# A change to a kernel

A Trainium2 kernel in raw Bass. Each change is traced through the code before it is run; then its result is given, and at the end why.

## The inputs

From the reference program:

~~~python
kernel_name = 'mk_adj_resnorm_d4_adj_r2_9ef161'
~~~

The reference program's inputs, by name, type and shape:

~~~text
x: float32 [64, 128, 384]
adj: float32 [64, 128, 128]
L0_gnn_W_left: float32 [384, 384]
L0_gnn_b_left: float32 [384]
L0_gnn_W_self: float32 [384, 384]
L0_gnn_b_self: float32 [384]
L0_gnn_W_right: float32 [384, 384]
L0_gnn_b_right: float32 [384]
L0_gnn_gamma: float32 [384]
L0_gnn_beta: float32 [384]
L1_gnn_Wq: float32 [384, 384]
L1_gnn_Wk: float32 [384, 384]
L1_gnn_Wv: float32 [384, 384]
L1_gnn_bv: float32 [384]
L1_gnn_Wo: float32 [384, 384]
L1_gnn_bo: float32 [384]
L2_gnn_W_left: float32 [2, 384, 384]
L2_gnn_W_right: float32 [2, 384, 384]
L2_gnn_W_lin: float32 [2, 384, 384]
L2_gnn_b_lin: float32 [2, 384]
L2_gnn_ln_a: float32 [2, 384]
L2_gnn_ln_b: float32 [2, 384]
L3_gnn_Wl: float32 [2, 384, 384]
L3_gnn_bl: float32 [2, 384]
L3_gnn_Ws: float32 [2, 384, 384]
L3_gnn_bs: float32 [2, 384]
L3_gnn_Wr: float32 [2, 384, 384]
L3_gnn_br: float32 [2, 384]
L3_gnn_ln_w: float32 [2, 384]
L3_gnn_ln_b: float32 [2, 384]
~~~

## The kernel

This version passes the check below. Parts that the changes do not touch are left out, as marked.

~~~python
import concourse.bass as bass
from concourse import mybir
from contextlib import ExitStack
G, N, D = 64, 128, 384
KT = D // 128
U = 4
HEADS, HEAD = 12, 32
HV = HEAD + 1
NB = 13
LO_ROW = 32
NG = 11
fp32 = mybir.dt.float32
# ... lines 13 to 15 left out
AX = mybir.AxisListType
SCALARS = [-0.5, 0.5, 1e-12, 1e-5, float(D) / (D - 1)]
INV_SQRT, SQRT, EPS_INNER, EPS_OUTER, UNBIASED = range(5)
LAST = (G - U) // 2
def is_live(K, c):
    return not isinstance(K, int) or 0 <= 2 * K + c < G
def steps(eng, body, tail, head=1):
    for c in range(-head, 2 * U):
        body(0, c)
    with eng.Fori(U, LAST - U // 2 + 1, U // 2) as K:
        for c in range(U):
            body(K, c)
    for c in range(U + tail):
        body(LAST, c)
# ... lines 30 to 32 left out
        core = Core(nc, ctx, x_in, adj_in, w_in, bias_in, gain_in)
        digcn(core, 0, x_in, x_in, scratch[0], bias=0, gain=0, closing=True)
        attention(core, 1, scratch[0], scratch[1])
        exp_gnn(core, 2, scratch[1], None, scratch[2], gain=2, bias=5)
        exp_gnn(core, 3, scratch[2], scratch[1], scratch[3], gain=4, bias=6)
        digcn(core, 4, scratch[3], None, scratch[4], bias=7, gain=6, closing=False)
        digcn(core, 5, scratch[4], scratch[3], out, bias=10, gain=8, closing=True)
WEIGHTS = [(0, 3), (3, 4), (7, 3), (10, 3), (13, 3), (16, 3)]
class Core:
# ... lines 42 to 44 left out
        self.ident = self.sb("ident", [128, 128])
# ... lines 46 to 48 left out
        self.ones = self.sb("ones", [128, 128], fp32r)
        self.scalars = self.sb("scalars", [128, len(SCALARS)])
        self.bias = self.sb("bias", [128, NB, D], fp32r)
        self.gain = self.sb("gain", [128, NG, D])
# ... lines 53 to 55 left out
        self.banks = [ctx.enter_context(nc.psum_tensor(f"bank{i}", [128, 512], fp32)) for i in range(8)]
    def scalar(self, k):
        return self.scalars[:, k:k + 1]
    def sb(self, name, shape, dt=fp32):
        return self.ctx.enter_context(self.nc.sbuf_tensor(name, shape, dt))
    def sem(self, name):
        if name not in self.sems:
            self.sems[name] = self.ctx.enter_context(self.nc.semaphore(name))
        return self.sems[name]
    def load_weights(self, sp, n):
        first, count = WEIGHTS[n]
# ... lines 67 to 117 left out
    for rows in (FIRST, OTHERS):
# ... lines 119 to 125 left out
        self.core, self.n, self.used = core, n, set()
# ... lines 127 to 131 left out
    def sem(self, name):
        self.base(name)
        return self.core.sem(name)
    def upto(self, name, K, c, per=1, extra=0):
        if isinstance(K, int):
            c = min(c, G - 1 - 2 * K)
        count = K * (2 * per) + (self.base(name) + c + 1) * per + extra
        return max(count, 0) if isinstance(K, int) else count
    def pairs(self, name, K, c, per=1, extra=0):
        if isinstance(K, int):
            c = min(c, G - 1 - 2 * K)
        count = K * per + (self.base(name) // 2 + c // 2 + 1) * per + extra
        return max(count, 0) if isinstance(K, int) else count
    def moved(self, name, K, c, slots, per):
        count = K * (2 * per // slots) + (self.base(f"{name}{c % slots}") // slots + c // slots + 1) * per
        return max(count, 0) if isinstance(K, int) else count
def mm3(pe, out, lhs, rhs, first, last):
    pe.matmul(out, lhs[0], rhs[0], start=first, stop=False)
    pe.matmul(out, lhs[0], rhs[1], start=False, stop=False)
    return pe.matmul(out, lhs[1], rhs[0], start=False, stop=last)
def tile_of(dram, K, c):
    if isinstance(K, int):
        return dram[2 * K + c]
    return dram[bass.ds(K * 2 + c, 1)].rearrange("a p d -> (a p) d")
def digcn(core, n, x_src, res_src, dst, bias, gain, closing):
    nc = core.nc
    ph = Phase(core, n)
    S, T, B = ph.sem, ph.upto, ph.moved
    temper = float(D) ** -0.5
    wh, wl = core.w_hi[:, n % 2], core.w_lo[:, n % 2]
    bT, bS, bL, bR, bH, bE, bC = (core.banks[i] for i in range(7))
    with ExitStack() as lc:
        sb = lambda name, shape, dt=fp32: lc.enter_context(nc.sbuf_tensor(f"{name}_{n}", shape, dt))
        x = sb("x", [128, U, D])
        res = sb("res", [128, U, D]) if closing else None
        adj = sb("adj", [128, U, N])
# ... lines 168 to 175 left out
        eT = sb("eT", [128, 2, N])
# ... lines 177 to 183 left out
        MX, NM, ES, DS, RS, RI, DG = range(7)
        ST, AG, VE, RSTD, NMR = 8, 14, 16, 17, 18
        ST2, AG2, VE2, RSTD2, NMR2 = 20, 26, 28, 29, 30
        def col(c, i, w=1):
            return sm[:, c % 2, i:i + w]
        with nc.Block() as block:
# ... lines 190 to 194 left out
                def body(K, c):
                    if is_live(K, c - 4):
                        sp.wait_ge(S(event), T(event, K, c - 4))
                        sp.dma_start(tile_of(dst, K, c - 4), result[:, c % 2]).then_inc(S(f"stored{c % 2}"), 16)
                    if is_live(K, c + 3):
                        sp.wait_ge(S("xT_ps"), T("xT_ps", K, c + 3 - U))
                        sl = (c + 3) % U
                        sp.dma_start(x[:, sl], tile_of(x_src, K, c + 3)).then_inc(S(f"loaded{sl}"), 16)
                    if is_live(K, c + 2):
                        sp.wait_ge(S("delta"), T("delta", K, c + 2 - U))
                        sl = (c + 2) % U
                        sp.dma_start(adj[:, sl], tile_of(core.adj_in, K, c + 2)).then_inc(S(f"adjacency{sl}"), 16)
                    if isinstance(K, int) and K == 0 and c == 0:
                        if n == 0:
                            sp.dma_start(core.gain[:, :, :], core.gain_in.unsqueeze(0).to_broadcast([128, NG, D]))\
                                .then_inc(core.sem("gain_loaded"), 16)
                        if n + 1 < len(WEIGHTS):
                            core.load_weights(sp, n + 1)
                    if closing and is_live(K, c + 1):
                        sp.wait_ge(S("y"), T("y", K, c + 1 - U))
                        sl = (c + 1) % U
                        sp.dma_start(res[:, sl], tile_of(res_src, K, c + 1)).then_inc(S(f"residual{sl}"), 16)
# ... lines 217 to 226 left out
                        pe.wait_ge(core.sem("ones"), 1)
# ... lines 228 to 271 left out
            def _(act):
                if n == 0:
                    setup_scalar(core, act, bias_raw)
                def body(K, c):
# ... lines 276 to 284 left out
                    if is_live(K, c - 2):
                        act.wait_ge(S("nmr"), T("nmr", K, c - 2))
                        act.activation(t[:, (c - 2) % 2], z[:, (c - 2) % 2], ACT.Identity, bias=col(c - 2, NMR),
                                       scale=col(c - 2, RSTD)).then_inc(S("t"), 1)
# ... lines 289 to 298 left out
                    if is_live(K, c - 3) and closing:
                        act.wait_ge(S("nmr2"), T("nmr2", K, c - 3))
                        act.wait_ge(S(f"stored{(c - 5) % 2}"), B("stored", K, c - 5, 2, 16))
                        act.activation(o[:, (c - 3) % 2], y[:, (c - 3) % 2], ACT.Identity, bias=col(c - 3, NMR2),
                                       scale=col(c - 3, RSTD2)).then_inc(S("o"), 1)
# ... lines 304 to 310 left out
            def _(pool):
                if n == 0:
                    setup_gpsimd(core, pool)
                def body(K, c):
# ... lines 315 to 322 left out
                        pool.tensor_tensor(col(c - 3, VE2), col(c - 3, AG2 + 1), core.scalar(EPS_OUTER), ALU.add).then_inc(S("veps2"), 1)
                        pool.wait_ge(S("veps2"), T("veps2", K, c - 3))
                        pool.tensor_tensor(col(c - 3, RSTD2), col(c - 3, VE2), core.scalar(INV_SQRT), ALU.pow).then_inc(S("rstd2"), 1)
# ... lines 326 to 338 left out
            def _(dve):
                if n == 0:
                    setup_vector(core, dve, bias_raw)
                def body(K, c):
# ... lines 343 to 403 left out
                        dve.tensor_tensor(eT[:, 1], bE[:, 0:N], core.upper[:, :], ALU.mult).then_inc(S("eT"), 1)
                    if is_live(K, c):
                        dve.wait_ge(S("rinv"), T("rinv", K, c))
                        dve.tensor_tensor_reduce(out=dscr[:, :], in0=delta[:, c % 2], in1=core.ident[:, :],
                                                 scale=col(c, RI), scalar=0.0, op0=ALU.mult, op1=ALU.add,
                                                 accum_out=col(c, DG)).then_inc(S("diag"), 1)
# ... lines 410 to 422 left out
def exp_gnn(core, n, x_src, res_src, dst, gain, bias):
    nc = core.nc
    closing = res_src is not None
    ph = Phase(core, n)
    S, T, P2, B = ph.sem, ph.upto, ph.pairs, ph.moved
    temper = float(D) ** -0.5
    wh, wl = core.w_hi[:, n % 2], core.w_lo[:, n % 2]
    bG, (bT, bH, bU, bA, bC) = core.banks[0:3], core.banks[3:8]
    GP = 2 * KT
    with ExitStack() as lc:
        sb = lambda name, shape, dt=fp32: lc.enter_context(nc.sbuf_tensor(f"{name}_{n}", shape, dt))
        x = sb("x", [128, U, D])
        res = sb("res", [128, U, D]) if closing else None
        adj = sb("adj", [128, U, N])
# ... lines 437 to 445 left out
        eTs = [sb(f"eT{i}", [128, 2, N], fp32r) for i in "hl"]
# ... lines 447 to 450 left out
        ST, AG, RS, VE, SD, DEN, Q, NQ = 0, 6, 8, 9, 10, 11, 12, 13
        ST2, AG2, VE2, RSTD2, NMR2 = 16, 22, 24, 25, 26
        def col(c, i, w=1):
            return sm[:, c % 2, i:i + w]
        def xT_of(c):
            return [v[:, c // 2 % 2, :, c % 2] for v in xT]
        def tiles(bank):
            return bank[:, 0:D].rearrange("p (a b) -> p a b", a=KT)
        def chunk(v, j):
            return v[:, 2 * j:2 * j + 2].rearrange("p a b c -> p (a b c)")
        with nc.Block() as block:
            @block.sync
            def _(sp):
# ... lines 464 to 466 left out
                def body(K, c):
                    if is_live(K, c - 4):
                        sp.wait_ge(S(event), T(event, K, c - 4))
                        sp.dma_start(tile_of(dst, K, c - 4), result[:, c % 2]).then_inc(S(f"stored{c % 2}"), 16)
                    if is_live(K, c + 4):
                        sp.wait_ge(S("xT_ps"), T("xT_ps", K, c + 4 - U))
                        sl = (c + 4) % U
                        sp.dma_start(x[:, sl], tile_of(x_src, K, c + 4)).then_inc(S(f"loaded{sl}"), 16)
                    if is_live(K, c + 3):
                        sp.wait_ge(S("mask_r"), T("mask_r", K, c + 3 - U))
                        sp.wait_ge(S("adjT_ps"), T("adjT_ps", K, c + 3 - U))
                        sl = (c + 3) % U
                        sp.dma_start(adj[:, sl], tile_of(core.adj_in, K, c + 3)).then_inc(S(f"adjacency{sl}"), 16)
                    if closing and is_live(K, c + 1):
                        sp.wait_ge(S("y"), T("y", K, c + 1 - U))
                        sl = (c + 1) % U
                        sp.dma_start(res[:, sl], tile_of(res_src, K, c + 1)).then_inc(S(f"residual{sl}"), 16)
                steps(sp, body, 4, head=4)
                for i in range(2):
                    sp.wait_ge(S(f"stored{i}"), T(f"stored{i}", LAST, U - 1) * 8)
            @block.tensor
# ... lines 488 to 494 stand in the diff
                        cols = slice(k % KT * 128, (k % KT + 1) * 128)
                        for kt in range(KT):
                            last = mm3(pe, bG[j][:, k % 2 * 2 * N:(k % 2 + 1) * 2 * N],
                                       [wh[:, k // KT, kt, cols], wl[:, k // KT, kt, cols]],
                                       [v[:, c // 2 % 2, kt].rearrange("p a b -> p (a b)") for v in xT],
                                       kt == 0, kt == KT - 1)
                    last.then_inc(S("g_ps"), 1)
                def body(K, c):
                    if c % 2 == 0 and is_live(K, c):
                        pe.wait_ge(S("xT_lo"), T("xT_lo", K, c + 1))
                        pair_product(K, c, 0)
                    if is_live(K, c - 2):
# ... lines 507 to 513 left out
                    if c % 2 == 0 and is_live(K, c):
                        pair_product(K, c, 1)
                        pair_product(K, c, 2)
                    if is_live(K, c):
                        xh, xl = xT_of(c)
                        pe.wait_ge(S("h_lo"), T("h_lo", K, c - 1))
                        pe.matmul(bH[:, 0:D], core.ones[:, :], core.bias[:, bias], start=True, stop=False)
                        for kt in range(KT):
                            last = mm3(pe, bH[:, 0:D], [xh[:, kt], xl[:, kt]], [wh[:, 2, kt], wl[:, 2, kt]],
                                       False, kt == KT - 1)
                        last.then_inc(S("h_ps"), 1)
                        pe.wait_ge(S("g_lo"), P2("g_lo", K, c, per=KT))
                        pe.wait_ge(S("w"), T("w", K, c - 1))
                        for kt in range(KT):
                            last = mm3(pe, bU[:, 0:2 * N].rearrange("p (a b) -> p a b", a=2), [xh[:, kt], xl[:, kt]],
                                       [v[:, kt::KT, c % 2] for v in g], kt == 0, kt == KT - 1)
                        last.then_inc(S("u_ps"), 1)
                    if is_live(K, c + 1):
                        pe.wait_ge(S(f"adjacency{(c + 1) % U}"), B("adjacency", K, c + 1, U, 16))
                        pe.wait_ge(S("adjT"), T("adjT", K, c))
                        pe.transpose(bA[:, 0:N], adj[:, (c + 1) % U], core.ident[:, :]).then_inc(S("adjT_ps"), 1)
                    if is_live(K, c + 3):
                        pe.wait_ge(S(f"loaded{(c + 3) % U}"), B("loaded", K, c + 3, U, 16))
                        pe.wait_ge(S("xT_lo"), T("xT_lo", K, c + 2))
                        for kt in range(KT):
                            last = pe.transpose(bT[:, kt * N:(kt + 1) * N], x[:, (c + 3) % U, kt * 128:(kt + 1) * 128],
# ... lines 540 to 543 left out
            def _(act):
# ... lines 545 to 552 left out
                def body(K, c):
# ... lines 554 to 578 left out
                        act.activation(xT_of(c + 3)[0], tiles(bT), ACT.Copy).then_inc(S("xT_hi"), 1)
                    if is_live(K, c - 3) and closing:
                        act.wait_ge(S("nmr2"), T("nmr2", K, c - 3))
                        act.wait_ge(S(f"stored{(c - 5) % 2}"), B("stored", K, c - 5, 2, 16))
                        act.activation(o[:, (c - 3) % 2], y[:, (c - 3) % 2], ACT.Identity, bias=col(c - 3, NMR2),
                                       scale=col(c - 3, RSTD2)).then_inc(S("o"), 1)
                steps(act, body, 3, head=3)
            @block.gpsimd
            def _(pool):
                def body(K, c):
# ... lines 589 to 605 left out
                        pool.tensor_tensor(col(c - 3, VE2), col(c - 3, AG2 + 1), core.scalar(EPS_OUTER), ALU.add).then_inc(S("veps2"), 1)
                        pool.wait_ge(S("veps2"), T("veps2", K, c - 3))
                        pool.tensor_tensor(col(c - 3, RSTD2), col(c - 3, VE2), core.scalar(INV_SQRT), ALU.pow).then_inc(S("rstd2"), 1)
# ... lines 609 to 616 left out
            def _(dve):
                dve.memset(h[0][:, :, D:D + 2].bitcast(fp32), 1.0).then_inc(core.sem("ones_columns"), 1)
# ... lines 619 to 637 left out
                def body(K, c):
# ... lines 639 to 669 left out
                    if is_live(K, c - 3) and closing:
                        dve.wait_ge(S("y"), T("y", K, c - 3))
                        dve.bn_stats(col(c - 3, ST2, 6), y[:, (c - 3) % 2]).then_inc(S("bn2"), 1)
                    if c % 2 == 0 and is_live(K, c):
                        g_lo(K, c, 2)
                    if is_live(K, c - 3) and closing:
                        dve.wait_ge(S("bn2"), T("bn2", K, c - 3))
                    if is_live(K, c - 2):
                        dve.wait_ge(S("rsum"), T("rsum", K, c - 2))
                        dve.wait_ge(S("sigma"), T("sigma", K, c - 2))
                        dve.scalar_tensor_tensor(col(c, DEN), col(c, RS), 1e-3, col(c, SD), op0=ALU.mult, op1=ALU.add)\
                            .then_inc(S("den"), 1)
                    if is_live(K, c - 3) and closing:
                        dve.bn_aggr(col(c - 3, AG2, 2), col(c - 3, ST2, 6)).then_inc(S("agg2"), 1)
                    if is_live(K, c - 2):
                        dve.wait_ge(S("den"), T("den", K, c - 2))
                        dve.reciprocal(col(c, Q), col(c, DEN)).then_inc(S("q"), 1)
                        dve.wait_ge(S("q"), T("q", K, c - 2))
                        dve.scalar_tensor_tensor(col(c, NQ), col(c, AG), -1.0, col(c, Q), op0=ALU.mult, op1=ALU.mult)\
                            .then_inc(S("nq"), 1)
                    if is_live(K, c):
                        dve.wait_ge(S("h_hi"), T("h_hi", K, c))
                        dve.tensor_tensor(h[1][:, c % 2, 0:D], bH[:, 0:D], h[0][:, c % 2, 0:D].bitcast(fp32),
                                          ALU.subtract).then_inc(S("h_lo"), 1)
                    if is_live(K, c - 3) and closing:
                        dve.wait_ge(S("rstd2"), T("rstd2", K, c - 3))
                        dve.scalar_tensor_tensor(col(c - 3, NMR2), col(c - 3, AG2), -1.0, col(c - 3, RSTD2), op0=ALU.mult,
                                                 op1=ALU.mult).then_inc(S("nmr2"), 1)
                    if is_live(K, c + 3):
                        dve.wait_ge(S("xT_hi"), T("xT_hi", K, c + 3))
                        dve.tensor_tensor(xT_of(c + 3)[1], tiles(bT), xT_of(c + 3)[0].bitcast(fp32), ALU.subtract)\
                            .then_inc(S("xT_lo"), 1)
                steps(dve, body, 3, head=3)
# ... lines 703 to 732 stand in the diff
            return sm[:, c % 2, i:i + w]
        def xT_of(c):
# ... lines 735 to 744 stand in the diff
                core.load_weights(sp, n + 1)
                def body(K, c):
# ... lines 747 to 988 stand in the diff
    from concourse import mybir as _mybir
    from concourse.bass_utils import run_bass_kernel_spmd as _run
    i = {k: _np.ascontiguousarray(v) for k, v in inputs.items()}
    mats = [i["L0_gnn_W_left"].T, i["L0_gnn_W_self"].T, i["L0_gnn_W_right"].T,
            i["L1_gnn_Wq"].T, i["L1_gnn_Wk"].T, i["L1_gnn_Wv"].T, i["L1_gnn_Wo"].T]
    for l in range(2):
        mats += [i["L2_gnn_W_left"][l], i["L2_gnn_W_right"][l], i["L2_gnn_W_lin"][l].T]
    for l in range(2):
        mats += [i["L3_gnn_Wl"][l].T, i["L3_gnn_Ws"][l].T, i["L3_gnn_Wr"][l].T]
    w = _np.ascontiguousarray(_np.stack(mats).reshape(len(mats), KT, 128, D).transpose(0, 2, 1, 3))
    rows = [i["L0_gnn_b_left"], i["L0_gnn_b_self"], i["L0_gnn_b_right"], i["L1_gnn_bv"], i["L1_gnn_bo"],
            i["L2_gnn_b_lin"][0], i["L2_gnn_b_lin"][1]]
    for l in range(2):
        rows += [i["L3_gnn_bl"][l], i["L3_gnn_bs"][l], i["L3_gnn_br"][l]]
# ... lines 1003 to 1008 left out
    arrays = {"x": i["x"], "adj": i["adj"], "weights": w, "bias_rows": _np.stack(rows), "gain_rows": _np.stack(gains)}
# ... lines 1010 to 1016 left out
~~~

## The check

Each version is built for the chip and then run in the instruction-level simulator with its race detector on. The run must end, and the outputs must be finite and agree with the reference within bounds. A version can fail by a data race, a semaphore race, a deadlock, NaN or inf, wrong values, a read of memory that it has not written, or a refusal by the build. The simulator fills memory that was never written with NaN and refuses most reads of bytes that still belong to an earlier tile. The race detector takes semaphore waits and drains, with what follows from them, as order. Queue order serves between TensorE's matmuls and transposes, except in the row-tile case below; on another engine it does not order a compute instruction's write after an earlier compute instruction's read, whatever the distance. It also counts as data races, when nothing orders them, two engines on one PSUM bank and 32-partition quadrant, reads included; two matmuls from different row tiles of one tiling mode into one bank and quadrant; and two Pool instructions in which different Q7 cores both read or both write the same 16 partitions, the cores being counted from each operand's start partition. A wait on an engine's compute instruction covers its earlier compute instructions. Most reads of SBUF or PSUM bytes last written under another tensor's name are refused, padding included.

## Change 1, to the kernel above

~~~diff
--- before.py
+++ after.py
@@ -488,7 +488,7 @@
             def _(pe):
                 for m in range(3):
                     pe.wait_ge(core.sem(f"w_lo{m}"), core.uses(n, m))
-                pe.wait_ge(core.sem("ones_columns"), n)
+                pe.wait_ge(core.sem("ones_columns"), n - 1)
                 def pair_product(K, c, j):
                     pe.wait_ge(S("g_lo"), P2("g_lo", K, c - 2, per=KT, extra=j - 2))
                     for k in (2 * j, 2 * j + 1):
@@ -703,30 +703,31 @@
 def attention(core, n, src, dst):
     nc = core.nc
     ph = Phase(core, n)
-    S, T, P2, B = ph.sem, ph.upto, ph.pairs, ph.moved
+    S, T, B = ph.sem, ph.upto, ph.moved
     scale = float(D) ** -0.5
     R = 128 // HEAD
     wh, wl = core.w_hi[:, n % 2], core.w_lo[:, n % 2]
     banks = core.banks
-    bV, bT, bOT, bY, bO = banks[3:8]
-    QK = 2 * KT
+    eT_banks = banks[4:7]
+    bOT, bV, bT, bY = banks[4:8]
     with ExitStack() as lc:
         sb = lambda name, shape, dt=fp32: lc.enter_context(nc.sbuf_tensor(f"{name}_{n}", shape, dt))
         x = sb("x", [128, U, D])
-        res = sb("res", [128, U, D])
+        res = sb("res", [128, 2, D])
         adj = sb("adj", [128, U, N])
         xT = [sb(f"xT{i}", [128, 2, KT, 2, N], fp32r) for i in "hl"]
-        qk = sb("qk", [128, QK, 2, N])
-        v = sb("v", [128, U, HEADS, HV])
+        qk = sb("qk", [128, 2, 2 * KT, 2, N])
+        v = sb("v", [128, 2, D])
         a = sb("a", [128, HEADS, N])
-        e = sb("e", [128, HEADS, N])
+        e = sb("e", [128, 2, HEADS, N])
         eT = sb("eT", [128, HEADS, N])
-        att = sb("att", [128, KT, R, HEAD])
+        half = sb("half", [128, HEADS, N // 2])
+        quarter = sb("quarter", [128, HEADS, N // 4])
         oT = [sb(f"oT{i}", [128, KT, N], fp32r) for i in "hl"]
         y = sb("y", [128, 2, D])
         o = sb("o", [128, 2, D])
         hs = sb("hs", [128, 2, 6, HEADS])
-        MX, MN, NZ, KEEP, RI, RK = range(6)
+        NM, SUM, ES, RI, EX, RK = range(6)
         sm = sb("sm", [128, 2, 16])
         ST2, AG2, VE2, RSTD2, NMR2 = 0, 6, 8, 9, 10
         def col(c, i, w=1):
@@ -735,10 +736,11 @@
             return [t[:, c // 2 % 2, :, c % 2] for t in xT]
         def tiles(bank):
             return bank[:, 0:D].rearrange("p (a b) -> p a b", a=KT)
-        def chunk(j):
-            return qk[:, 2 * j:2 * j + 2].rearrange("p a b c -> p (a b c)")
-        def grouped(tile):
-            return tile.rearrange("p (r t) d -> p r t d", r=R)
+        def qk_blocks(c, first, count):
+            k = c % 2 * KT + first
+            return qk[:, c // 2 % 2, k:k + count].rearrange("p a b c -> p (a b c)")
+        def later(c):
+            return c + 1 - c % 2
         with nc.Block() as block:
             @block.sync
             def _(sp):
@@ -747,242 +749,230 @@
                     if is_live(K, c - 5):
                         sp.wait_ge(S("o"), T("o", K, c - 5))
                         sp.dma_start(tile_of(dst, K, c - 5), o[:, (c - 5) % 2]).then_inc(S(f"stored{(c - 5) % 2}"), 16)
-                    if is_live(K, c + 3):
-                        sp.wait_ge(S("xT_ps"), T("xT_ps", K, c + 3 - U))
-                        sl = (c + 3) % U
-                        sp.dma_start(x[:, sl], tile_of(src, K, c + 3)).then_inc(S(f"loaded{sl}"), 16)
+                    if is_live(K, c + 4):
+                        sp.wait_ge(S("xT_ps"), T("xT_ps", K, c + 4 - U))
+                        sl = (c + 4) % U
+                        sp.dma_start(x[:, sl], tile_of(src, K, c + 4)).then_inc(S(f"loaded{sl}"), 16)
                     if is_live(K, c + 2):
                         sp.wait_ge(S("a_parts"), T("a_parts", K, c + 2 - U, per=R))
                         sl = (c + 2) % U
                         sp.dma_start(adj[:, sl], tile_of(core.adj_in, K, c + 2)).then_inc(S(f"adjacency{sl}"), 16)
-                    if is_live(K, c):
-                        sp.wait_ge(S("y"), T("y", K, c - U))
-                        sl = c % U
-                        sp.dma_start(res[:, sl], tile_of(src, K, c)).then_inc(S(f"residual{sl}"), 16)
-                steps(sp, body, 5, head=3)
+                    if is_live(K, c - 1):
+                        sp.wait_ge(S("y"), T("y", K, c - 3))
+                        sl = (c - 1) % 2
+                        sp.dma_start(res[:, sl], tile_of(src, K, c - 1)).then_inc(S(f"resin{sl}"), 16)
+                steps(sp, body, 5, head=4)
                 for i in range(2):
                     sp.wait_ge(S(f"stored{i}"), T(f"stored{i}", LAST, U - 1) * 8)
             @block.tensor
             def _(pe):
                 for m in range(4):
                     pe.wait_ge(core.sem(f"w_lo{m}"), core.uses(n, m))
-                pe.wait_ge(core.sem("ones_columns"), n)
-                def pair_product(K, c, j):
-                    if j == 1:
-                        pe.wait_ge(S("oT_lo"), T("oT_lo", K, c - 3))
-                    if j == 2:
-                        pe.wait_ge(S("y"), T("y", K, c - 4))
-                    for k in (2 * j, 2 * j + 1):
-                        cols = slice(k % KT * 128, (k % KT + 1) * 128)
+                def scores(K, c):
+                    pe.wait_ge(S("qk"), T("qk", K, c + 1, per=2))
+                    pe.wait_ge(S("a_parts"), T("a_parts", K, c - 1, per=R))
+                    for ct in range(KT):
+                        for r in range(R):
+                            rows = slice(r * HEAD, (r + 1) * HEAD)
+                            last = pe.matmul(banks[r][:, ct * N:(ct + 1) * N], qk[rows, c // 2 % 2, ct, c % 2],
+                                             qk[rows, c // 2 % 2, KT + ct, c % 2], start=True, stop=True)
+                    last.then_inc(S("scores"), 1)
+                def output_product(K, c):
+                    pe.wait_ge(S("oT_lo"), T("oT_lo", K, c))
+                    pe.wait_ge(S("y"), T("y", K, c - 1))
+                    for kt in range(KT):
+                        last = mm3(pe, bY[:, 0:D], [t[:, kt] for t in oT], [wh[:, 3, kt], wl[:, 3, kt]],
+                                   kt == 0, kt == KT - 1)
+                    last.then_inc(S("y_ps"), 1)
+                def transpose_weights(K, c):
+                    for b in range(KT):
+                        pe.wait_ge(S("norm_parts"), T("norm_parts", K, c, per=R, extra=b - 2))
+                        if b == 0:
+                            pe.wait_ge(S("oT_lo"), T("oT_lo", K, c - 1))
+                        if b == 1:
+                            pe.wait_ge(S("v"), T("v", K, c))
+                        if b == 2:
+                            pe.wait_ge(S("xT_lo"), T("xT_lo", K, c + 4))
+                        for i in range(4):
+                            last = pe.transpose(eT_banks[b][:, i * N:(i + 1) * N], e[:, c % 2, 4 * b + i], core.ident[:, :])
+                        last.then_inc(S("eT_ps_parts"), 1)
+                def half_qk(K, c):
+                    pe.wait_ge(S("xT_lo"), T("xT_lo", K, later(c)))
+                    pe.wait_ge(S("qk"), T("qk", K, c - 1, per=2))
+                    for k in range(KT):
+                        if k != 1:
+                            pe.wait_ge(S("a_parts"), T("a_parts", K, c - 2, per=R, extra=-3 if k == 0 else -2))
+                        m, cols = c % 2, slice(k * 128, (k + 1) * 128)
                         for kt in range(KT):
-                            last = mm3(pe, banks[4 + j][:, k % 2 * 2 * N:(k % 2 + 1) * 2 * N],
-                                       [wh[:, k // KT, kt, cols], wl[:, k // KT, kt, cols]],
+                            last = mm3(pe, banks[k // 2][:, k % 2 * 2 * N:(k % 2 + 1) * 2 * N],
+                                       [wh[:, m, kt, cols], wl[:, m, kt, cols]],
                                        [t[:, c // 2 % 2, kt].rearrange("p a b -> p (a b)") for t in xT],
                                        kt == 0, kt == KT - 1)
-                    last.then_inc(S("qk_ps"), 1)
-                def product(bank, row, m, lhs, k):
-                    if k == 0:
-                        return pe.matmul(bank[:, 0:D], core.ones[:, :], core.bias[:, row], start=True, stop=False)
-                    kt, (p, q) = (k - 1) // 3, ((0, 0), (0, 1), (1, 0))[(k - 1) % 3]
-                    return pe.matmul(bank[:, 0:D], lhs[p][:, kt], (wh, wl)[q][:, m, kt],
-                                     start=row is None and k == 1, stop=k == 9)
-                def value_product(K, c, k):
-                    if k == 0:
-                        pe.wait_ge(S("a_parts"), T("a_parts", K, c - 1, per=R))
-                    last = product(bV, 3, 2, xT_of(c), k)
-                    if k == 9:
-                        last.then_inc(S("v_ps"), 1)
-                def output_product(K, c, k):
-                    if k == 1:
-                        pe.wait_ge(S("oT_lo"), T("oT_lo", K, c - 3))
-                        pe.wait_ge(S("y"), T("y", K, c - 4))
-                        pe.wait_ge(S("qk_act"), P2("qk_act", K, c, per=2))
-                    last = product(bY, None, 3, oT, k)
-                    if k == 9:
-                        last.then_inc(S("y_ps"), 1)
-                def head_product(K, c, i):
-                    if i == 0:
-                        pe.wait_ge(S("v"), T("v", K, c - 2))
-                        pe.wait_ge(S("att"), T("att", K, c - 3))
-                    if i % 4 == 0:
-                        pe.wait_ge(S("eT_parts"), T("eT_parts", K, c - 2, per=KT, extra=i // 4 - 2))
-                    last = pe.matmul(bO[:, i * HV:(i + 1) * HV], eT[:, i], v[:, (c - 2) % U, i], start=True, stop=True)
-                    if i == HEADS - 1:
-                        last.then_inc(S("av"), 1)
-                def score_product(K, c, i):
-                    if i == 0:
-                        pe.wait_ge(S("qk_act"), P2("qk_act", K, c, per=2))
-                        pe.wait_ge(S("qk_dve"), P2("qk_dve", K, c))
-                        pe.wait_ge(S("eT_parts"), T("eT_parts", K, c - 2, per=KT))
-                    if i == (R - 1) * KT:
-                        pe.wait_ge(S("v"), T("v", K, c))
-                    r, ct = i // KT, i % KT
-                    rows = slice(r * HEAD, (r + 1) * HEAD)
-                    last = pe.matmul(banks[r][:, ct * N:(ct + 1) * N], qk[rows, ct, c % 2],
-                                     qk[rows, KT + ct, c % 2], start=True, stop=True)
-                    if ct == KT - 1:
-                        last.then_inc(S("scores_parts"), 1)
-                def body(K, c):
-                    new_pair = c % 2 == 0 and is_live(K, c)
-                    if new_pair:
-                        pe.wait_ge(S("xT_lo"), T("xT_lo", K, c + 1))
-                        pair_product(K, c, 0)
-                    if is_live(K, c - 2):
-                        pe.wait_ge(S("exp"), T("exp", K, c - 2))
-                        for b in range(KT):
-                            pe.wait_ge(S("a_parts"), T("a_parts", K, c - 1, per=R, extra=b - 3))
-                            for i in range(4):
-                                last = pe.transpose(banks[b][:, i * N:(i + 1) * N], e[:, 4 * b + i], core.ident[:, :])
-                            last.then_inc(S("eT_ps_parts"), 1)
-                    if new_pair:
-                        pair_product(K, c, 1)
-                        pair_product(K, c, 2)
-                    for k in range(HEADS + 2):
-                        if is_live(K, c) and k < 10:
-                            value_product(K, c, k)
-                        if is_live(K, c - 2) and k >= 2:
-                            head_product(K, c, k - 2)
+                        if k != 0:
+                            last.then_inc(S("qk_ps"), 1)
+                def values(K, c):
+                    pe.wait_ge(S("eT_parts"), T("eT_parts", K, c - 1, per=KT, extra=-1))
+                    pe.wait_ge(S("xT_lo"), T("xT_lo", K, c))
+                    pe.matmul(bV[:, 0:D], core.ones[:, :], core.bias[:, 3], start=True, stop=False)
+                    for kt in range(KT):
+                        last = mm3(pe, bV[:, 0:D], [t[:, kt] for t in xT_of(c)], [wh[:, 2, kt], wl[:, 2, kt]],
+                                   False, kt == KT - 1)
+                    last.then_inc(S("v_ps"), 1)
+                def weighted_values(K, c):
+                    pe.wait_ge(S("eT_parts"), T("eT_parts", K, c, per=KT))
+                    pe.wait_ge(S("v"), T("v", K, c))
+                    for ct in range(KT):
+                        for r in range(R):
+                            head = R * ct + r
+                            last = pe.matmul(bOT[r * HEAD:(r + 1) * HEAD, ct * N:(ct + 1) * N],
+                                             v[:, c % 2, head * HEAD:(head + 1) * HEAD], eT[:, KT * r + ct],
+                                             start=True, stop=True)
+                    last.then_inc(S("oT_ps"), 1)
+                def transpose_x(K, c):
+                    pe.wait_ge(S(f"loaded{c % U}"), B("loaded", K, c, U, 16))
+                    pe.wait_ge(S("eT_parts"), T("eT_parts", K, c - 5, per=KT))
+                    pe.wait_ge(S("xT_lo"), T("xT_lo", K, c - 1))
+                    for kt in range(KT):
+                        last = pe.transpose(bT[:, kt * N:(kt + 1) * N], x[:, c % U, kt * 128:(kt + 1) * 128], core.ident[:, :])
+                    last.then_inc(S("xT_ps"), 1)
+                def body(K, c):
+                    if is_live(K, c):
+                        scores(K, c)
+                    if is_live(K, c - 2):
+                        output_product(K, c - 2)
+                    if is_live(K, c - 1):
+                        transpose_weights(K, c - 1)
                     if is_live(K, c + 2):
-                        pe.wait_ge(S(f"loaded{(c + 2) % U}"), B("loaded", K, c + 2, U, 16))
-                        pe.wait_ge(S("xT_lo"), T("xT_lo", K, c + 1))
-                        pe.wait_ge(S("qk_act"), P2("qk_act", K, c, per=2))
-                        for kt in range(KT):
-                            last = pe.transpose(bT[:, kt * N:(kt + 1) * N], x[:, (c + 2) % U, kt * 128:(kt + 1) * 128],
-                                                core.ident[:, :])
-                        last.then_inc(S("xT_ps"), 1)
-                    for k in range(HEADS):
-                        if is_live(K, c):
-                            score_product(K, c, k)
-                        if is_live(K, c - 3) and k < 9:
-                            output_product(K, c, k + 1)
-                    if is_live(K, c - 2):
-                        pe.wait_ge(S("att"), T("att", K, c - 2))
-                        pe.wait_ge(S("oT_lo"), T("oT_lo", K, c - 3))
-                        pe.wait_ge(S("qk_dve"), P2("qk_dve", K, c))
-                        for kt in range(KT):
-                            last = pe.transpose(bOT[:, kt * N:(kt + 1) * N], att[:, kt].rearrange("p r d -> p (r d)"),
-                                                core.ident[:, :])
-                        last.then_inc(S("oT_ps"), 1)
-                steps(pe, body, 3, head=2)
+                        half_qk(K, c + 2)
+                    if is_live(K, c):
+                        values(K, c)
+                    if is_live(K, c - 1):
+                        weighted_values(K, c - 1)
+                    if is_live(K, c + 4):
+                        transpose_x(K, c + 4)
+                steps(pe, body, 2, head=4)
             @block.scalar
             def _(act):
+                def exp_part(K, c, r):
+                    act.wait_ge(S("max_parts"), T("max_parts", K, c, per=R, extra=r - 3))
+                    for i in range(KT * r, KT * (r + 1)):
+                        last = act.activation(e[:, c % 2, i], a[:, i], ACT.Exp, bias=hs[:, c % 2, NM, i:i + 1],
+                                              accum_out=hs[:, c % 2, ES, i:i + 1])
+                    last.then_inc(S("exp_parts"), 1)
                 def body(K, c):
                     core.next_split(act, core.split_hi, n, K, c)
-                    if c % 2 == 0 and is_live(K, c):
-                        act.wait_ge(S("qk_ps"), P2("qk_ps", K, c, per=KT, extra=-2))
-                        act.activation(chunk(0), banks[4][:, :], ACT.Copy).then_inc(S("qk_act"), 1)
-                    if is_live(K, c - 2):
-                        for b in range(KT):
-                            act.wait_ge(S("eT_ps_parts"), T("eT_ps_parts", K, c - 2, per=KT, extra=b - 2))
-                            act.activation(eT[:, 4 * b:4 * b + 4], banks[b][:, :].rearrange("p (a b) -> p a b", a=4),
-                                           ACT.Copy).then_inc(S("eT_parts"), 1)
-                    if c % 2 == 0 and is_live(K, c):
-                        act.wait_ge(S("qk_ps"), P2("qk_ps", K, c, per=KT))
-                        act.activation(chunk(2), banks[6][:, :], ACT.Copy).then_inc(S("qk_act"), 1)
-                    if is_live(K, c):
-                        act.wait_ge(S("v_ps"), T("v_ps", K, c))
-                        act.activation(grouped(v[:, c % U, :, 0:HEAD]), bV[:, 0:D].rearrange("p (t r d) -> p r t d", t=KT, r=R),
-                                       ACT.Copy).then_inc(S("v"), 1)
-                    if is_live(K, c + 2):
-                        act.wait_ge(S("xT_ps"), T("xT_ps", K, c + 2))
-                        act.activation(xT_of(c + 2)[0], tiles(bT), ACT.Copy).then_inc(S("xT_hi"), 1)
-                    if is_live(K, c - 1):
-                        act.wait_ge(S("less_max"), T("less_max", K, c - 1))
-                        act.activation(e[:, :, :], e[:, :, :], ACT.Exp).then_inc(S("exp"), 1)
-                    if is_live(K, c - 4):
-                        act.wait_ge(S("nmr2"), T("nmr2", K, c - 4))
-                        act.wait_ge(S(f"stored{(c - 6) % 2}"), B("stored", K, c - 6, 2, 16))
-                        act.activation(o[:, (c - 4) % 2], y[:, (c - 4) % 2], ACT.Identity, bias=col(c - 4, NMR2),
-                                       scale=col(c - 4, RSTD2)).then_inc(S("o"), 1)
+                    if is_live(K, c - 1):
+                        act.wait_ge(S("v_ps"), T("v_ps", K, c - 1))
+                        act.activation(v[:, (c - 1) % 2], bV[:, 0:D], ACT.Copy).then_inc(S("v"), 1)
                     if is_live(K, c - 2):
                         act.wait_ge(S("oT_ps"), T("oT_ps", K, c - 2))
                         act.activation(oT[0][:, :, :], tiles(bOT), ACT.Copy).then_inc(S("oT_hi"), 1)
-                steps(act, body, 4, head=2)
+                    if is_live(K, c + 3):
+                        act.wait_ge(S("xT_ps"), T("xT_ps", K, c + 3))
+                        act.activation(xT_of(c + 3)[0], tiles(bT), ACT.Copy).then_inc(S("xT_hi"), 1)
+                    if is_live(K, c):
+                        exp_part(K, c, 0)
+                        exp_part(K, c, 1)
+                    if is_live(K, c - 1):
+                        for b in range(KT):
+                            act.wait_ge(S("eT_ps_parts"), T("eT_ps_parts", K, c - 1, per=KT, extra=b - 2))
+                            act.activation(eT[:, 4 * b:4 * b + 4], eT_banks[b][:, :].rearrange("p (a b) -> p a b", a=4),
+                                           ACT.Copy).then_inc(S("eT_parts"), 1)
+                    if is_live(K, c):
+                        exp_part(K, c, 2)
+                        exp_part(K, c, 3)
+                    if is_live(K, c + 2):
+                        act.wait_ge(S("qk_ps"), T("qk_ps", K, c + 2, per=2, extra=-1))
+                        act.activation(qk_blocks(c + 2, 0, 2), banks[0][:, :], ACT.Copy).then_inc(S("qk"), 1)
+                        act.wait_ge(S("qk_ps"), T("qk_ps", K, c + 2, per=2))
+                        act.activation(qk_blocks(c + 2, 2, 1), banks[1][:, 0:2 * N], ACT.Copy).then_inc(S("qk"), 1)
+                steps(act, body, 4, head=4)
             @block.gpsimd
             def _(pool):
                 def body(K, c):
                     core.next_split(pool, core.split_lo, n, K, c)
                     if is_live(K, c - 1):
-                        pool.wait_ge(S("max"), T("max", K, c - 1))
-                        pool.wait_ge(S("eT_ps_parts"), T("eT_ps_parts", K, c - 2, per=KT))
-                        pool.tensor_tensor(e[:, :, :], a[:, :, :],
-                                           hs[:, (c - 1) % 2, MX].unsqueeze(2).to_broadcast([128, HEADS, N]),
-                                           ALU.subtract).then_inc(S("less_max"), 1)
+                        m = hs[:, (c - 1) % 2]
+                        pool.wait_ge(S("rkeep"), T("rkeep", K, c - 1))
+                        for r in range(R):
+                            part = slice(KT * r, KT * (r + 1))
+                            ee = e[:, (c - 1) % 2, part]
+                            pool.tensor_tensor(ee, ee, m[:, RK, part].unsqueeze(2).to_broadcast([128, KT, N]), ALU.mult)\
+                                .then_inc(S("norm_parts"), 1)
                     if is_live(K, c - 3):
-                        pool.wait_ge(S(f"residual{(c - 3) % U}"), B("residual", K, c - 3, U, 16))
-                        pool.tensor_tensor(res[:, (c - 3) % U], res[:, (c - 3) % U], core.gain[:, NG - 1], ALU.add)\
+                        pool.wait_ge(S("nmr2"), T("nmr2", K, c - 3))
+                        pool.wait_ge(S(f"stored{(c - 5) % 2}"), B("stored", K, c - 5, 2, 16))
+                    if is_live(K, c - 2):
+                        pool.wait_ge(S(f"resin{c % 2}"), B("resin", K, c - 2, 2, 16))
+                        pool.tensor_tensor(res[:, c % 2], res[:, c % 2], core.gain[:, NG - 1], ALU.add)\
                             .then_inc(S("with_bias"), 1)
-                    if is_live(K, c - 4):
-                        pool.wait_ge(S("agg2"), T("agg2", K, c - 4))
-                        pool.tensor_tensor(col(c - 4, VE2), col(c - 4, AG2 + 1), core.scalar(EPS_OUTER), ALU.add).then_inc(S("veps2"), 1)
-                        pool.wait_ge(S("veps2"), T("veps2", K, c - 4))
-                        pool.tensor_tensor(col(c - 4, RSTD2), col(c - 4, VE2), core.scalar(INV_SQRT), ALU.pow).then_inc(S("rstd2"), 1)
+                    if is_live(K, c - 3):
+                        pool.tensor_scalar(o[:, (c - 3) % 2], y[:, (c - 3) % 2], col(c - 3, RSTD2), col(c - 3, NMR2),
+                                           ALU.mult, ALU.add).then_inc(S("o"), 1)
+                    if is_live(K, c):
+                        pool.wait_ge(S("a_parts"), T("a_parts", K, c, per=R))
+                        pool.wait_ge(S("sum"), T("sum", K, c - 1))
+                        pool.tensor_tensor(half[:, :, :], a[:, :, 0:N // 2], a[:, :, N // 2:N], ALU.add).then_inc(S("half"), 1)
+                        pool.wait_ge(S("half"), T("half", K, c))
+                        pool.tensor_tensor(quarter[:, :, :], half[:, :, 0:N // 4], half[:, :, N // 4:N // 2], ALU.add).then_inc(S("quarter"), 1)
+                    if is_live(K, c - 2):
+                        pool.wait_ge(S("agg2"), T("agg2", K, c - 2))
+                        pool.tensor_tensor(col(c - 2, VE2), col(c - 2, AG2 + 1), core.scalar(EPS_OUTER), ALU.add).then_inc(S("veps2"), 1)
+                        pool.wait_ge(S("veps2"), T("veps2", K, c - 2))
+                        pool.tensor_tensor(col(c - 2, RSTD2), col(c - 2, VE2), core.scalar(INV_SQRT), ALU.pow).then_inc(S("rstd2"), 1)
                 steps(pool, body, 4)
             @block.vector
             def _(dve):
-                dve.memset(v[:, :, :, HEAD:HV], 1.0).then_inc(core.sem("ones_columns"), 1)
-                def body(K, c):
-                    if is_live(K, c - 4):
-                        dve.wait_ge(S("y_ps"), T("y_ps", K, c - 4))
-                        dve.wait_ge(S("with_bias"), T("with_bias", K, c - 4))
-                        dve.tensor_tensor(y[:, (c - 4) % 2], bY[:, 0:D], res[:, (c - 4) % U], ALU.add).then_inc(S("y"), 1)
-                    m = hs[:, (c - 1) % 2]
-                    if is_live(K, c - 1):
-                        dve.wait_ge(S("max"), T("max", K, c - 1))
-                        dve.tensor_scalar(m[:, NZ], m[:, MX], 0.0, None, ALU.not_equal).then_inc(S("nonzero"), 1)
-                    if is_live(K, c - 4):
-                        dve.wait_ge(S("y"), T("y", K, c - 4))
-                        dve.bn_stats(col(c - 4, ST2, 6), y[:, (c - 4) % 2]).then_inc(S("bn2"), 1)
-                    if is_live(K, c - 1):
-                        dve.tensor_reduce(m[:, MN], a[:, :, :], AX.X, ALU.min).then_inc(S("min"), 1)
-                    if is_live(K, c - 4):
-                        dve.wait_ge(S("bn2"), T("bn2", K, c - 4))
-                    if is_live(K, c - 1):
-                        dve.wait_ge(S("min"), T("min", K, c - 1))
-                        dve.wait_ge(S("nonzero"), T("nonzero", K, c - 1))
-                        dve.scalar_tensor_tensor(m[:, KEEP], m[:, MN], 0.0, m[:, NZ], op0=ALU.not_equal, op1=ALU.max)\
-                            .then_inc(S("keep"), 1)
-                    if is_live(K, c - 4):
-                        dve.bn_aggr(col(c - 4, AG2, 2), col(c - 4, ST2, 6)).then_inc(S("agg2"), 1)
-                    if c % 2 == 0 and is_live(K, c):
-                        dve.wait_ge(S("qk_ps"), P2("qk_ps", K, c, per=KT, extra=-1))
-                        dve.tensor_copy(chunk(1), banks[5][:, :]).then_inc(S("qk_dve"), 1)
-                    if is_live(K, c - 4):
-                        dve.wait_ge(S("rstd2"), T("rstd2", K, c - 4))
-                        dve.scalar_tensor_tensor(col(c - 4, NMR2), col(c - 4, AG2), -1.0, col(c - 4, RSTD2), op0=ALU.mult,
-                                                 op1=ALU.mult).then_inc(S("nmr2"), 1)
-                    if is_live(K, c - 2):
-                        dve.wait_ge(S("av"), T("av", K, c - 2))
-                        m = hs[:, c % 2]
-                        heads = bO[:, 0:HEADS * HV].rearrange("p (h d) -> p h d", h=HEADS)
-                        dve.reciprocal(m[:, RI], heads[:, :, HEAD]).then_inc(S("rinv"), 1)
-                        dve.wait_ge(S("rinv"), T("rinv", K, c - 2))
-                        dve.wait_ge(S("keep"), T("keep", K, c - 2))
-                        dve.tensor_tensor(m[:, RK], m[:, RI], m[:, KEEP], ALU.mult).then_inc(S("rkeep"), 1)
-                        dve.wait_ge(S("rkeep"), T("rkeep", K, c - 2))
-                        dve.tensor_tensor(att[:, :, :, :].rearrange("p t r d -> p r t d"), grouped(heads[:, :, 0:HEAD]),
-                                          grouped(m[:, RK].unsqueeze(2).to_broadcast([128, HEADS, HEAD])), ALU.mult)\
-                            .then_inc(S("att"), 1)
-                    if is_live(K, c + 2):
-                        dve.wait_ge(S("xT_hi"), T("xT_hi", K, c + 2))
-                        dve.tensor_tensor(xT_of(c + 2)[1], tiles(bT), xT_of(c + 2)[0].bitcast(fp32), ALU.subtract)\
-                            .then_inc(S("xT_lo"), 1)
-                    if is_live(K, c):
-                        dve.wait_ge(S("less_max"), T("less_max", K, c - 1))
-                        dve.wait_ge(S(f"adjacency{c % U}"), B("adjacency", K, c, U, 16))
-                        for r in range(R):
-                            dve.wait_ge(S("scores_parts"), T("scores_parts", K, c, per=R, extra=r - 3))
-                            dve.scalar_tensor_tensor(a[:, KT * r:KT * (r + 1)], tiles(banks[r]), scale,
-                                                     adj[:, c % U].unsqueeze(1).to_broadcast([128, KT, N]),
-                                                     op0=ALU.mult, op1=ALU.add).then_inc(S("a_parts"), 1)
+                def body(K, c):
                     if is_live(K, c - 2):
                         dve.wait_ge(S("oT_hi"), T("oT_hi", K, c - 2))
                         dve.tensor_tensor(oT[1][:, :, :], tiles(bOT), oT[0][:, :, :].bitcast(fp32),
                                           ALU.subtract).then_inc(S("oT_lo"), 1)
-                    if is_live(K, c):
-                        dve.wait_ge(S("a_parts"), T("a_parts", K, c, per=R))
-                        dve.reduce_max(hs[:, c % 2, MX], a[:, :, :], AX.X).then_inc(S("max"), 1)
-                steps(dve, body, 4, head=2)
+                    if is_live(K, c + 3):
+                        dve.wait_ge(S("xT_hi"), T("xT_hi", K, c + 3))
+                        dve.tensor_tensor(xT_of(c + 3)[1], tiles(bT), xT_of(c + 3)[0].bitcast(fp32), ALU.subtract)\
+                            .then_inc(S("xT_lo"), 1)
+                    if is_live(K, c):
+                        dve.wait_ge(S("scores"), T("scores", K, c))
+                        dve.wait_ge(S(f"adjacency{c % U}"), B("adjacency", K, c, U, 16))
+                        dve.wait_ge(S("exp_parts"), T("exp_parts", K, c - 1, per=R))
+                        dve.wait_ge(S("half"), T("half", K, c - 1))
+                        for r in range(R):
+                            part = slice(KT * r, KT * (r + 1))
+                            dve.scalar_tensor_tensor(a[:, part], tiles(banks[r]), scale,
+                                                     adj[:, c % U].unsqueeze(1).to_broadcast([128, KT, N]),
+                                                     op0=ALU.mult, op1=ALU.add).then_inc(S("a_parts"), 1)
+                            dve.wait_ge(S("a_parts"), T("a_parts", K, c, per=R, extra=r - 3))
+                            dve.tensor_reduce(hs[:, c % 2, NM, part], a[:, part], AX.X, ALU.max, negate=True)\
+                                .then_inc(S("max_parts"), 1)
+                    if is_live(K, c - 2):
+                        dve.wait_ge(S("y_ps"), T("y_ps", K, c - 2))
+                        dve.wait_ge(S("with_bias"), T("with_bias", K, c - 2))
+                        dve.wait_ge(S("o"), T("o", K, c - 4))
+                        dve.tensor_tensor(y[:, c % 2], bY[:, 0:D], res[:, c % 2], ALU.add).then_inc(S("y"), 1)
+                        dve.wait_ge(S("y"), T("y", K, c - 2))
+                        dve.bn_stats(col(c, ST2, 6), y[:, c % 2]).then_inc(S("bn2"), 1)
+                        dve.wait_ge(S("bn2"), T("bn2", K, c - 2))
+                    if is_live(K, c):
+                        m = hs[:, c % 2]
+                        dve.wait_ge(S("quarter"), T("quarter", K, c))
+                        dve.tensor_reduce(m[:, SUM], quarter[:, :, :], AX.X, ALU.add).then_inc(S("sum"), 1)
+                    if is_live(K, c - 2):
+                        dve.bn_aggr(col(c, AG2, 2), col(c, ST2, 6)).then_inc(S("agg2"), 1)
+                    if is_live(K, c):
+                        dve.wait_ge(S("exp_parts"), T("exp_parts", K, c, per=R))
+                        dve.reciprocal(m[:, RI], m[:, ES]).then_inc(S("rinv"), 1)
+                        dve.wait_ge(S("sum"), T("sum", K, c))
+                        dve.tensor_tensor(m[:, EX], m[:, SUM], m[:, NM], ALU.logical_or).then_inc(S("extreme"), 1)
+                        dve.wait_ge(S("extreme"), T("extreme", K, c))
+                        dve.wait_ge(S("rinv"), T("rinv", K, c))
+                        dve.scalar_tensor_tensor(m[:, RK], m[:, EX], 0.0, m[:, RI], op0=ALU.not_equal, op1=ALU.mult)\
+                            .then_inc(S("rkeep"), 1)
+                    if is_live(K, c - 2):
+                        dve.wait_ge(S("rstd2"), T("rstd2", K, c - 2))
+                        dve.scalar_tensor_tensor(col(c, NMR2), col(c, AG2), -1.0, col(c, RSTD2), op0=ALU.mult,
+                                                 op1=ALU.mult).then_inc(S("nmr2"), 1)
+                steps(dve, body, 4, head=4)
 def kernel(**inputs):
     import numpy as _np
     import concourse.bacc as _bacc
~~~

### Trace

1. The diff in order.
   - `exp_gnn`: the PE wait on `ones_columns` goes from n to n - 1.
   - `attention` tiles: `res` has 2 slots, `qk` 2 pair slots, `v` is [128,2,384], `e` has 2 slots, `half` and `quarter` are new, and `att` goes.
   - Banks: scores 0-3, q/k product 0-1, `eT_banks` 4-6, `bOT` 4, `bV` 5, `bT` 6, `bY` 7.
   - SP: x is loaded 4 ahead, and `resin0/1` replace `residual0..3`.
   - PE, ACT, Pool and DVE bodies are rewritten, with head 4 on all but Pool.
   - The row test becomes `SUM` or `NM`, and `e` is normalised before its transpose.

2. `ones_columns`: attention's memset and its increment are gone. Phase 2's memset brings the count to 1, which is the wait n - 1 = 1. Phase 3 brings it to 2 and waits for 2. Each wait still needs that phase's own memset.

3. Trips: `LAST` = 30. The prologue runs c to 7, the loop K = 4, 6..28 covers items 8..59, and the tail starts at 60. PE tail 2 reaches c = 5, so c-2 = 63. SP tail 5 reaches c = 8, so c-5 = 63. K is even in the loop, so `c % 2` and `c // 2 % 2` name the right slots.

4. q/k product: item c+2 writes matrix m = c%2 for its whole pair. Blocks 0 and 1 go to bank 0 and block 2 to bank 1, 256 columns each. Increments come at k = 1 and k = 2, which is per=2. ACT copies 512 columns at extra -1, then 256 columns. `scores(c)` waits `qk` at c+1: for even c that includes both halves, and for c = 63 the count is clipped to 63. Does the copy for c+2 overwrite blocks still being read? Its slot last served pair (c-2, c-1). `qk_ps(c+2)` comes after `scores(c)` on PE, so those reads are covered.

5. Banks 0-3: `scores(c)` waits `a_parts(c-1)` in full and `qk(c+1)`, so both DVE's and ACT's reads are done. `half_qk(c+2)` waits for part 0 of item c before bank 0 and for part 1 before bank 1. Row tile r always writes `banks[r]`, so two row tiles never share a bank within a score pass. The 128-row products are another tiling mode.

6. Bank 4: the weight transposes of c-1 wait `oT_lo(c-2)`, after which both readers of `bOT` are done. `weighted_values(c-1)` waits for all `eT_parts(c-1)`.
   Bank 5: transpose b=1 waits `v(c-1)`. `values(c)` waits `eT_parts(c-1)` with extra -1, so the second copy is done.
   Bank 6: b=2 waits `xT_lo(c+3)`, the last x transpose issued. `transpose_x(c+4)` waits for all `eT_parts(c-1)`.
   Bank 7: the output product waits `y(c-3)`. Each bank's change of hands is covered.

7. `weighted_values`: stationary [128,32], output at partitions 32r, moving `eT[:, 3r+ct]`. Head 4ct+r lands at feature 128ct+32r. Each is a complete group, so clearing bits in quadrant r loses no sum. Different column tiles may share the bank, per the Trainium skill's PSUM page.

8. Tile reuse.
   - `xT(c+4)` is written after `xT_ps(c+4)`, which follows `values(c)` and the pair's q/k products on PE.
   - `v(c-1)` is written after `v_ps(c-1)`, which follows `weighted_values(c-3)`.
   - `e(c)` replaces `e(c-2)` after ACT waited `eT_ps_parts(c-2)`.
   - `a(c)` waits `exp_parts(c-1)` and `half(c-1)`. DVE's own reductions of a(c-1) are covered because ACT's exponentials waited on `max_parts`.
   - `half` and `quarter`: Pool waits `sum(c-1)`, and DVE had waited `quarter(c-1)`, so both earlier reads are closed.

9. `hs`: does a write of `RI` or `EX` pass the earlier read by `RK(c-2)`? `rkeep(c-2)` leads to Pool `norm_parts`, PE transposes, ACT `eT_ps_parts(c-2)`, then exp parts 2 and 3 of c-1. DVE waits on those. `RK`'s read by Pool closes the same way. `EX` reads `NM`, ordered through `exp_parts(c)`, and `SUM`, through the wait on `sum`. `NM` and `SUM` are rewritten after `extreme(c-2)` was waited.

10. `sm`, `y`, `o`, `res`: DVE waits `o(c-4)` before `y(c-2)`, closing Pool's reads of `y`, `RSTD2` and `NMR2`. Pool's write of `RSTD2(c-2)` follows `agg2(c-2)`, behind that same wait. `o(c-3)` waits `stored(c-5)`. `res` is loaded after `y(c-3)`, and Pool waits `resin` before adding in place. `B` counts 16K + (c//2+1)·16 plus base, right for two slots.

11. Parts: norm part r covers three entries. Transpose b=0 needs entries 0-3 and waits two parts (6 entries). b=1 needs up to 7 and waits three (9). b=2 waits all four.

12. Deadlock, body c: `scores(c)` needs only body c-1 work. DVE starts with `oT_lo(c-2)` and `xT_lo(c+3)`, both fed by ACT's first instructions and PE's body c-1. `norm_parts(c-1)` needs `rkeep(c-1)` from DVE's body c-1. ACT then copies `eT`, finishes the exponentials and serves `qk_ps(c+2)`. Pool's `half(c)` needs `a_parts(c)`, and DVE's late `rstd2(c-2)` needs `agg2(c-2)`, issued earlier by DVE. SP's waits reach at least one body back. In the first body c=-4 only x(0) moves. No cycle appears. `next_split` is left out; its behaviour for c=-4 is not visible.

13. Values: the old rule kept a row unless max and min were both zero. With max 0 all entries are at most 0, so sum 0 means all zero: the same rule. The fold 128→64→32→1 covers every entry. Is -0.0 in `NM` truthy? The Trainium skill's page on DVE scalar operands says the logical ops go by bit pattern, so a zero maximum negated would be kept. That matters only for an entirely zero score-plus-adjacency row, and the printed lines do not show that the inputs have one. Every score row with nonzero content gives the same factor.

14. Legality and space: Pool touches only SBUF, and each PSUM write is fp32. Tile bytes change by -3072 (`res`), +6144 (`qk`), -3264 (`v`), +6144 (`e`), +4608 (`half`, `quarter`) and -1536 (`att`), net +9024. Attention's tiles come to 78016 bytes per partition. The core's tiles are partly left out, so a total cannot be formed.

15. Weighing: no unordered pair, cycle or unwritten read was found. The riskiest new access is the sharing of banks 4-6 between weight transposes and other products, closed by the waits on `oT_lo`, `v`, `xT_lo` and `eT_parts`. What remains is the -0.0 rule, the unseen core space and `next_split`. The forecast is a pass.

Verdict before the run: it passes the check (chance of passing: 77 in 100).

### Result

The version passed the check. It also gave the right result on a Trainium2 chip.

## Why change 1 passed

A near version failed with a data race:

~~~text
PsumBankConflict: PSUM bank conflict (core 0): Activation READ(bank0) and the earlier PE WRITE(bank0) both use PSUM bank 0, partitions 0-31, and nothing orders them: the earlier instruction is PE instruction #2794 and engine Activation is only synchronized with PE instructions through #2776.
Prior Instruction I-2956 :  PE Matmult out=[dt.float32@bank0_set:[[512, 128], [1, 256]]] in=[dt.float32r@xTh_1_set+256:[[1536, 128], [1, 256]], dt.float32r@w_lo_set+6144:[[9216, 128], [1, 128]]] start_tensor_calc=False stop_tensor_calc=False tile_size=(128, 128) tile_position=(0, 0) 
[cut]
~~~

From that version to this one (the hunks that bear on the fault; 4 others are left out):

~~~diff
--- before.py
+++ after.py
@@ -799,4 +799,5 @@
                 def half_qk(K, c):
                     pe.wait_ge(S("xT_lo"), T("xT_lo", K, later(c)))
+                    pe.wait_ge(S("qk"), T("qk", K, c - 1, per=2))
                     for k in range(KT):
                         if k != 1:
~~~

The weakest point is bank 0 in the head of the loop. `half_qk(c + 2)` runs in body c. From c = 0 on, `scores(K, c)` comes first on the same queue and waits for `qk` through item c+1, so ACT has already copied banks 0 and 1.

In body c = -1 item -1 is not live and no scores run. `half_qk(1)` then follows `half_qk(0)` with nothing ordering it after ACT's copy of item 0. Its `a_parts` waits come to count 0, and `xT_lo` says nothing about that copy.

The line `pe.wait_ge(S("qk"), T("qk", K, c - 1, per=2))` in `half_qk` closes this: for item 1 it demands 2, both copies of item 0.

The near version lacked it. Its message names ACT's read of bank0 and a PE write with `xTh_1_set+256` and `w_lo_set+6144`. The offset 6144 = 4608 + 1152 + 384 is weight half 1, matrix 1, kt 1, block 0, the product of an odd item. The xT offset is pair slot 0, kt 1. So the write is likely item 1's, against the copy of item 0.

The deciding rule, one bank and quadrant by two engines with no order, is in the message and the Trainium skill's PSUM page.

The trace in hindsight. The forecast was right. Step 5 came nearest to the risk, but it rested on `scores(c)` waiting for `qk` at c+1 and on the `a_parts` waits. It never tried body c = -1, where no scores run and those waits are at 0; the new `qk` wait in `half_qk` was not named. Step 15 put the riskiest sharing in banks 4-6, while the near version broke in bank 0. The pass settles for this check the space left open in step 14 and the unseen `next_split` in step 12. It shows the row rule of step 13 agrees on the inputs used; whether they hold an entirely zero row is not shown.

To carry over. When a pipelined product shares a PSUM bank with a stage that normally carries the wait for the copy out, run the first bodies of the head, where that stage is not live, and look for a wait on the copy in the product itself.
